# A change to a kernel

A Trainium2 kernel in raw Bass. Each change is traced through the code before it is run; then its result is given, and at the end why.

## The inputs

From the reference program:

~~~python
kernel_name = 'mk_seq_preln_d1_jaxref_r8_32d78f'
~~~

The reference program's inputs, by name, type and shape:

~~~text
L0_attn_inputs: float32 [8, 512, 128]
L0_attn_ln1_g: float32 [128]
L0_attn_ln1_b: float32 [128]
L0_attn_Wq: float32 [128, 16, 8]
L0_attn_Wk: float32 [128, 16, 8]
L0_attn_Wv: float32 [128, 16, 8]
L0_attn_Whq: float32 [16, 8, 32]
L0_attn_Whk: float32 [16, 8, 32]
L0_attn_Wo: float32 [16, 8, 128]
L0_attn_ln2_g: float32 [128]
L0_attn_ln2_b: float32 [128]
L0_attn_W1: float32 [128, 512]
L0_attn_b1: float32 [512]
L0_attn_W2: float32 [512, 128]
L0_attn_b2: float32 [128]
L0_ffn_wqkv: float32 [2, 128, 1536]
L0_ffn_q_scale: float32 [2, 64]
L0_ffn_k_scale: float32 [2, 64]
L0_ffn_wo: float32 [2, 512, 128]
L0_ffn_ln_g: float32 [2, 128]
L0_ffn_ln_b: float32 [2, 128]
L0_ffn_w1: float32 [2, 128, 682]
L0_ffn_b1: float32 [2, 682]
L0_ffn_w2: float32 [2, 341, 128]
L0_ffn_b2: float32 [2, 128]
~~~

## The kernel

This version passes the check below. Parts that the changes do not touch are left out, as marked.

~~~python
from contextlib import ExitStack
import numpy as np
import concourse.bass as bass
from concourse import mybir
ALU = mybir.AluOpType
ACT = mybir.ActivationFunctionType
AX = mybir.AxisListType
F32 = mybir.dt.float32
F16 = mybir.dt.float16
BF16 = mybir.dt.bfloat16
P = 128
B, S, D = 8, 512, 128
DEPTH = 2
TPB = S // P
NT = B * TPB
H, DH, NB = 16, 8, 32
MLP = 512
SHIFT = 64.0
# ... lines 19 to 22 left out
LEAD_PREP = 49
TILE_SLOTS = 8
FIRST_STEP, LAST_STEP = -10, 18
FIRST_SLOT = FIRST_STEP - LEAD_PREP
# ... lines 27 to 46 left out
def tile_at_step(n, step):
    return every(n + LEAD_PREP - step, TILE_SLOTS, NT)
# ... lines 49 to 57 left out
                          (late, "xn", tile_at_step(n, -8))):
# ... lines 59 to 61 left out
STACK_PARTS = ((1, 0), (0, 0), (1, 1), (0, 1))
# ... lines 63 to 76 left out
def build(nc, a, debug=None):
    with ExitStack() as ctx:
# ... lines 79 to 81 left out
        X = sb("X", [P, NT, D])
        Z = sb("Z", [P, NT, D])
        R1 = sb("R1", [P, NT])
# ... lines 85 to 123 left out
        for side in range(2):
# ... lines 125 to 144 left out
    w = {"ident": sb("ident", [P, P]), "w1": sb("w1", [P, MLP]), "w2": sb("w2", [P, MLP // P, D]),
         "b1": sb("b1", [P, MLP // P]), "ln2": sb("ln2", [P, 2]), "b2_rows": sb("b2_rows", [P, D])}
# ... lines 147 to 173 left out
def store_tokens(nc, a, src):
    with nc.semaphore("stored") as stored, nc.Block() as block:
        @block.sync
        def _(sp):
            sp.dma_start(a["out"].rearrange("b (t p) d -> p (b t) d", p=P), src[:]).then_inc(stored, 16)
            sp.wait_ge(stored, 16)
def clustered_attention(nc, a, X, Z, R1, stats, mlp_loads):
    with ExitStack() as ctx:
# ... lines 182 to 185 left out
        def sem(name):
            return a["semaphores"].enter_context(nc.semaphore(name))
        ident = sb("ident", [P, P])
        ident16 = sb("ident16", [P, P], F16)
        w_qkv = sb("w_qkv", [P, 3, D])
        w_qT = sb("w_qT", [P, 2, D])
        w_hash = sb("w_hash", [P, 2, H * NB])
        w_cl = sb("w_cl", [P, 2, H * NB])
        w_o = sb("w_o", [P, D])
        ln1 = sb("ln1", [P, 2])
        xn = sb("xn", [P, 2, D])
        xnT = sb("xnT", [P, 2, P])
        qkv = sb("qkv", [P, 2, 3, D])
        cl = sb("cl", [P, 2, 2, H * NB])
        cl_max = sb("cl_max", [P, 2, 2, H])
        cl_half = sb("cl_half", [P, 2, H, NB // 2])
        cl_quarter = sb("cl_quarter", [P, 2, H, NB // 4])
        cl_sum = sb("cl_sum", [P, 2, H])
        cl_inv = sb("cl_inv", [P, 2, H])
        stack_tok = sb("stack_tok", [P, 2, H, P], F16)
        stack = sb("stack", [P, 2, 2, H, S], F16)
        v_pad = sb("v_pad", [P, 2, TPB, H, 32])
# ... lines 208 to 213 left out
        att_tok = sb("att_tok", [P, TPB, H, DH])
        att_T = sb("att_T", [P, S])
        scores_ps = ps("scores_ps", [P, 2, S])
        max_ps = ps("max_ps", [P, 2, S])
        heads_ps = ps("heads_ps", [P, S])
        bench_ps = ps("bench", [P, BENCH_BANKS, S])
        in_stats = sb("in_stats", [P, NT, 6])
        moments = sb("in_moments", [P, NT, 2])
# ... lines 222 to 232 stand in the diff
        r0_done, r0_sq_done, var1_done = sem("in_r0_done"), sem("in_r0_sq_done"), sem("in_var1_done")
# ... lines 234 to 239 stand in the diff
        xn_made = sem("xn_made")
        xnT_made = sem("xnT_made")
        qkv_made = sem("qkv_made")
        cl_max_made = [sem(f"cl_max_made{side}") for side in range(2)]
        cl_sub_made = [sem(f"cl_sub_made{side}") for side in range(2)]
        cl_exp_made = [sem(f"cl_exp_made{side}") for side in range(2)]
        cl_half_made = [sem(f"cl_half_made{side}") for side in range(2)]
        cl_quarter_made = [sem(f"cl_quarter_made{side}") for side in range(2)]
        cl_sum_made = [sem(f"cl_sum_made{side}") for side in range(2)]
        cl_inv_made = [sem(f"cl_inv_made{side}") for side in range(2)]
        cl_share_made = [sem(f"cl_share_made{side}") for side in range(2)]
        hi_made = [sem(f"hi_made{side}") for side in range(2)]
        lo_made = [sem(f"lo_made{side}") for side in range(2)]
        v_made = sem("v_made")
        stack_made = {(side, half): sem(f"stack_made_{side}{half}") for side, half in STACK_PARTS}
# ... lines 255 to 267 left out
        def pairs(ap):
            return ap.rearrange("p (a e) n -> p a e n", e=2)
        def in_stack(side, features, at, width, copies):
            runs = [[width, copies], [1, width]] if copies > 1 else [[1, width]]
            return bass.AP(stack_tok[:].tensor, side * H * P + (96 if features else 0) + at,
                           [[2 * H * P, P], [2 * P, H // 2], [32 if features else P + 32, 2]] + runs)
        def inverse_of(side):
            return cl_inv[:, side, :].unsqueeze(2).to_broadcast([P, H, NB])
        def features_of(x, side):
# ... lines 277 to 290 stand in the diff
                step, x = before(use)
                if step == "xn":
                    pe.wait_ge(xnT_made, x + 1)
                elif step == "qkv":
                    pe.wait_ge(qkv_made, x + 1)
                elif step in ("clq", "clk"):
                    pe.wait_ge(cl_sub_made[step == "clk"], x + 1)
                elif step == "heads_out":
                    pe.wait_ge(att_made, x + 1)
                elif step == "att_t":
                    pe.wait_ge(att_T_made, x + 1)
                elif step == "proj":
                    pe.wait_ge(proj_added, x + 1)
                elif step == "shift":
# ... lines 305 to 310 left out
                    pe.wait_ge(exp_made, u)
                for i in range(2):
                    h = 4 * g + 2 * pr + i
                    mm = nc.tensor.matmul(scores_ps[:, i, :], stack[:, par, 1, h, kt * P:(kt + 1) * P],
                                          stack[:, par, 0, h, :], start=True, stop=True)
                mm.then_inc(scored, 1)
# ... lines 317 to 322 stand in the diff
                elif g == 0 and qt == 3:
                    pe.wait_ge(stack_made[0, 0], 16 * (last + 1))
                elif g == 2 and w == 0:
                    pe.wait_ge(stack_made[1, 1], 16 * (last + 1))
                    pe.wait_ge(stack_made[0, 1], 16 * (last + 1))
                if u > 0:
                    pe.wait_ge(max_made, u)
                for e in range(2):
                    rows = slice(FEATURES[e], FEATURES[e] + 3 * DH)
# ... lines 332 to 348 left out
            def fill_bench(use):
# ... lines 350 to 353 left out
                if step == "xn":
                    pe.wait_ge(xn_made, x + 1)
                    mm = nc.tensor.transpose(bench[:, 0:P], xn[:, x % 2, :], ident[:])
                elif step == "qkv":
                    pe.wait_ge(xnT_made, x + 1)
                    if x == 0:
                        pe.wait_ge(w_cl_made, 1)
                    mm = nc.tensor.matmul(bench[:, 0:3 * D], xnT[:, x % 2, :],
                                          w_qkv[:].rearrange("p a b -> p (a b)"), start=True, stop=True)
# ... lines 363 to 367 left out
                elif step == "heads_out":
                    pe.wait_ge(heads_moved, x + 1)
                    for qt in range(TPB):
                        mm = nc.tensor.transpose(bench[:, qt * P:(qt + 1) * P],
                                                 heads_raw[:, qt * P:(qt + 1) * P], ident[:])
                elif step == "att_t":
                    pe.wait_ge(att_made, 4 * (x + 1))
                    for qt in range(TPB):
                        mm = nc.tensor.transpose(bench[:, qt * P:(qt + 1) * P],
                                                 att_tok[:, qt].rearrange("p h f -> p (h f)"), ident[:])
                elif step == "proj":
                    pe.wait_ge(att_T_made, x + 1)
                    for qt in range(TPB):
                        mm = nc.tensor.matmul(bench[:, qt * D:(qt + 1) * D],
                                              att_T[:, qt * P:(qt + 1) * P], w_o[:],
                                              start=True, stop=True)
                elif step == "shift":
                    pe.wait_ge(shift_made, x + 1)
                    for qt in range(TPB):
                        mm = nc.tensor.transpose(bench16[0:4, qt * P:(qt + 1) * P],
                                                 shift_tok[:, qt], ident16[:])
# ... lines 389 to 397 left out
                if s["scores"] is not None:
                    make_scores(s["scores"])
                for use in late:
                    fill_bench(use)
            over_slots(slot)
        @block.vector
# ... lines 404 to 433 stand in the diff
            def cluster_max(x, side):
                scores = filled(("clq", "clk")[side], x).rearrange("p (h n) -> p h n", n=NB)
                nc.vector.tensor_reduce(cl_max[:, x % 2, side, :], scores, AX.X,
                                        ALU.max).then_inc(cl_max_made[side], 1)
            def cluster_subtract(x, side):
                scores = filled(("clq", "clk")[side], x).rearrange("p (h n) -> p h n", n=NB)
                dve.wait_ge(cl_max_made[side], x + 1)
                if x >= 2:
                    dve.wait_ge(lo_made[side], x - 1)
                nc.vector.tensor_tensor(
                    cl[:, x % 2, side].rearrange("p (h n) -> p h n", n=NB), scores,
                    cl_max[:, x % 2, side, :].unsqueeze(2).to_broadcast([P, H, NB]),
                    ALU.subtract).then_inc(cl_sub_made[side], 1)
            def invert_sum(x, side):
                dve.wait_ge(cl_sum_made[side], x + 1)
                if x >= 1:
# ... lines 450 to 484 stand in the diff
                dve.wait_ge(inv_made, x + 1)
                if x % 4 == 0 and x // 4 > 0:
                    dve.wait_ge(att_T_made, x // 4)
                nc.vector.tensor_tensor(att_tok[:, :, 4 * (x % 4):4 * (x % 4) + 4, :],
                                        v[:, :, :, 0:DH],
                                        inv_sum[:].unsqueeze(3).to_broadcast([P, TPB, 4, DH]),
                                        ALU.mult).then_inc(att_made, 1)
            def add_projection(x):
                zz = Z[:, x * TPB:(x + 1) * TPB, :]
                nc.vector.tensor_tensor(zz, filled("proj", x).rearrange("p (t d) -> p t d", d=D), zz,
                                        ALU.add).then_inc(proj_added, 1)
            def token_stats(x):
                dve.wait_ge(proj_added, x + 1)
                for t in range(x * TPB, (x + 1) * TPB):
                    nc.vector.bn_stats(stats[:, t, :], Z[:, t, :])
            def row_maxima(u):
                w, grp = u % UNITS, u // UNITS
                dve.wait_ge(max_scored, u + 1)
                nc.vector.tensor_reduce(row_max[:, grp % 2, w // 2, :, w % 2], max_ps[:], AX.X,
                                        ALU.max).then_inc(max_made, 1)
            def slot(n):
                s = streams(n)
# ... lines 507 to 516 stand in the diff
                    add_projection(s["proj"])
                if s["stats"] is not None:
                    token_stats(s["stats"])
                if s["max"] is not None:
                    row_maxima(s["max"])
            over_slots(slot)
# ... lines 523 to 540 stand in the diff
                act.wait_ge(bench_filled, BENCH_ORDER[(step, x)] + 1)
                return bench_ps[:, bank_of((step, x)), :]
            def exponentiate(u):
                c, pr = u // 2, u % 2
                act.wait_ge(scored, u + 1)
                if c >= 4:
                    act.wait_ge(pv_made, c - 3)
                nc.scalar.activation(prob[:, c % 4, 2 * pr:2 * pr + 2, :], scores_ps[:],
                                     ACT.Exp, scale=1.0 / LOGIT_SCALE).then_inc(exp_made, 1)
            def turn_input(x):
                nc.scalar.activation(xnT[:, x % 2, :], filled("xn", x)[:, 0:P], ACT.Identity,
                                     bias=ln1[:, 1:2], scale=ln1[:, 0:1]).then_inc(xnT_made, 1)
            def take_qkv(x):
                bench = filled("qkv", x)
                if x >= 2:
                    act.wait_ge(v_made, x - 1)
                    act.wait_ge(lo_made[0], x - 1)
                    act.wait_ge(lo_made[1], x - 1)
                nc.scalar.activation(qkv[:, x % 2].rearrange("p a b -> p (a b)"), bench[:, 0:3 * D],
                                     ACT.Copy).then_inc(qkv_made, 1)
            def shift_tokens(grp):
# ... lines 562 to 564 left out
                nc.scalar.activation(shift_tok[:], row_max[:, grp % 2].rearrange("p q e j -> p q (e j)"), ACT.Copy,
                                     scale=1.0 / SHIFT).then_inc(shift_made, 1)
            def shift_rows(x):
                bench = filled("shift", x)
                if x > 0:
                    act.wait_ge(shift_placed, 32 * x)
                nc.scalar.activation(shift_row[:], bench.bitcast(F16)[0:4, 0:S], ACT.Copy).then_inc(shift_row_made, 1)
            def cluster_exp(x, side):
                act.wait_ge(cl_sub_made[side], x + 1)
                e = cl[:, x % 2, side]
# ... lines 575 to 582 stand in the diff
                    shift_rows(s["shift"])
# ... lines 584 to 589 stand in the diff
                    if g > 0:
                        act.wait_ge(att_made, g)
                    nc.scalar.activation(heads_raw[:], heads_ps[:], ACT.Copy).then_inc(heads_moved, 1)
                if tile_at_step(n, 3) is not None:
                    take_qkv(tile_at_step(n, 3))
                if tile_at_step(n, -7) is not None:
                    turn_input(tile_at_step(n, -7))
                if s["att_t"] is not None:
                    nc.scalar.activation(att_T[:], filled("att_t", s["att_t"]), ACT.Copy).then_inc(att_T_made, 1)
# ... lines 599 to 601 left out
        @block.gpsimd
        def _(pool):
            nc.gpsimd.memset(stack_tok[:], 0.0).then_inc(cleared, 1)
            nc.gpsimd.memset(v_pad[:], 0.0).then_inc(cleared, 1)
            pool.wait_ge(cleared, 2)
            for e in range(2):
# ... lines 608 to 621 stand in the diff
                b, t = x // TPB, x % TPB
                pool.wait_ge(qkv_made, x + 1)
                if b >= 2:
                    pool.wait_ge(pv_made, 16 * (b - 2) + 13 + t)
                nc.gpsimd.tensor_copy(v_pad[:, b % 2, t, :, 0:DH],
                                       qkv[:, x % 2, 2].rearrange("p (h f) -> p h f", f=DH)).then_inc(v_made, 1)
            def halve(x, side):
                e, half = share_of(x, side), cl_half[:, side]
                pool.wait_ge(cl_exp_made[side], x + 1)
                if x >= 1:
# ... lines 632 to 648 stand in the diff
                nc.gpsimd.tensor_copy(in_stack(side, 1, (0, DH)[side], DH, 2),
                                      feat.unsqueeze(3).to_broadcast([P, H // 2, 2, 2, DH])).then_inc(hi_made[side], 1)
            def take_rest(x, side):
                pool.wait_ge(hi_made[side], x + 1)
                nc.gpsimd.tensor_tensor(in_stack(side, 0, (2 * NB, 0)[side], NB, 1), pairs(share_of(x, side)),
                                        in_stack(side, 0, NB, NB, 1), ALU.subtract)
# ... lines 655 to 677 stand in the diff
                    row, h = FEATURES[e] + 3 * DH, 4 * (g % 4) + e
                    sp.dma_start(stack[row:row + 1, g // 4 % 2, 0, h:h + 3:2, :],
                                 shift_row[2 * e:2 * e + 2, :]).then_inc(shift_placed, 16)
            def turn_stack(x, side, half):
                b, t = x // TPB, x % TPB
                sp.wait_ge(lo_made[side], x + 1)
                if t == 0 and b >= 2:
                    sp.wait_ge(scored, SLOTS * (b - 2) + 16 * (half + 1))
                sp.dma_start_transpose(stack[:, b % 2, side, 8 * half:8 * half + 8, t * P:(t + 1) * P],
                                       stack_tok[:, side, 8 * half:8 * half + 8, :].rearrange("p h c -> p (h c)")
                                       ).then_inc(stack_made[side, half], 16)
            def slot(n):
                if streams(n)["shift"] is not None:
                    place_shift(streams(n)["shift"])
                for step, (side, half) in zip((12, 14, 16, 18), STACK_PARTS):
                    if tile_at_step(n, step) is not None:
                        turn_stack(tile_at_step(n, step), side, half)
# ... lines 695 to 700 left out
def mlp_and_turn(nc, a, X, Z, stats, weights, next_loads, XT):
    MC = MLP // P
    with ExitStack() as ctx:
# ... lines 704 to 707 left out
        def sem(name):
            return a["semaphores"].enter_context(nc.semaphore("mlp_" + name))
        ident, w1, w2, b1, ln2, b2_rows = (weights[x] for x in ("ident", "w1", "w2", "b1", "ln2", "b2_rows"))
        eps_in, eps_out = sb("eps_in", [P, 1]), sb("eps_out", [P, 1])
        moments = sb("moments", [P, NT, 2])
        dev, inv_dev, minus_mean = sb("dev", [P, NT]), sb("inv_dev", [P, NT]), sb("minus_mean", [P, NT])
# ... lines 714 to 728 left out
        moments_done, dev_done, inv_done, shift_done = sem("moments"), sem("dev"), sem("inv"), sem("shift")
# ... lines 730 to 737 left out
        def tiles(buf, b):
# ... lines 739 to 745 left out
        def _(sp):
            for dst, src in next_loads:
                sp.dma_start(dst, src).then_inc(loaded, 16)
            sp.wait_ge(loaded, 16 * len(next_loads))
        @block.vector
        def _(dve):
            nc.vector.memset(eps_in[:], 1e-6)
            nc.vector.memset(eps_out[:], 1e-5)
            for t in range(NT):
                nc.vector.bn_aggr(moments[:, t, :], stats[:, t, :]).then_inc(moments_done, 1)
            dve.wait_ge(dev_done, 1)
            nc.vector.reciprocal(inv_dev[:], dev[:]).then_inc(inv_done, 1)
            dve.wait_ge(inv_done, 1)
            nc.vector.scalar_tensor_tensor(out=minus_mean[:], in0=moments[:, :, 0], scalar=-1.0, in1=inv_dev[:],
                                           op0=ALU.mult, op1=ALU.mult).then_inc(shift_done, 1)
            def slot(n):
# ... lines 762 to 767 left out
                nc.vector.tensor_tensor(tiles(X, b), o_ps[:, par].rearrange("p (t d) -> p t d", d=D),
                                        base[:, par], ALU.add).then_inc(added, 1)
                dve.wait_ge(added, b + 1)
                for t in range(TPB):
                    nc.vector.bn_stats(out_stats[:, par, t], X[:, b * TPB + t, :]).then_inc(out_stats_done, 1)
# ... lines 773 to 775 left out
                for t in range(TPB):
                    nc.vector.bn_aggr(out_moments[:, par, t], out_stats[:, par, t]).then_inc(out_moments_done, 1)
# ... lines 778 to 780 left out
                nc.vector.reciprocal(out_inv[:, par], out_dev[:, par]).then_inc(out_inv_done, 1)
# ... lines 782 to 787 left out
        def _(pool):
            def slot(n):
# ... lines 790 to 794 left out
                nc.gpsimd.tensor_tensor(base[:, b % 2], tiles(X, b), tiles(Z, b), ALU.add).then_inc(base_half, 1)
                pool.wait_ge(base_half, b + 1)
                nc.gpsimd.tensor_tensor(base[:, b % 2], base[:, b % 2],
                                        b2_rows[:].unsqueeze(1).to_broadcast([P, TPB, D]),
                                        ALU.add).then_inc(base_made, 1)
            run(pool, slot)
        @block.scalar
        def _(act):
            act.wait_ge(moments_done, NT)
            nc.scalar.activation(dev[:], moments[:, :, 1], ACT.Sqrt, bias=eps_in[:]).then_inc(dev_done, 1)
            act.wait_ge(shift_done, 1)
            def centre(b):
                if b - 1 > 0:
                    act.wait_ge(turned, b - 1)
                for t in range(TPB):
                    T = b * TPB + t
                    ins = nc.scalar.activation(y[:, b % 2, t, :], Z[:, T, :], ACT.Identity,
                                               bias=minus_mean[:, T:T + 1], scale=inv_dev[:, T:T + 1])
                ins.then_inc(y_made, 1)
            def take_yT(b):
# ... lines 815 to 817 left out
                nc.scalar.activation(yT[:, b % 2, :], t_ps[:], ACT.Identity, bias=ln2[:, 1:2],
                                     scale=ln2[:, 0:1]).then_inc(yT_made, 1)
            def hidden(b, c):
# ... lines 821 to 823 left out
                nc.scalar.activation(hid[:, b % 2, c, :], h_ps[:, c, :], ACT.Relu,
                                     bias=b1[:, c:c + 1]).then_inc(h_made, 1)
            def deviation(b):
# ... lines 827 to 829 left out
                nc.scalar.activation(out_dev[:, b % 2], out_moments[:, b % 2, :, 1], ACT.Sqrt,
                                     bias=eps_out[:]).then_inc(out_dev_done, 1)
            def normalise(b):
# ... lines 833 to 835 left out
                for t in range(TPB):
                    ins = nc.scalar.activation(w[:, b % 2, t, :], X[:, b * TPB + t, :], ACT.Identity,
                                               bias=out_shift[:, b % 2, t:t + 1], scale=out_inv[:, b % 2, t:t + 1])
                ins.then_inc(w_made, 1)
            def take_turned(b):
                act.wait_ge(out_turned, b + 1)
                nc.scalar.activation(XT[:, b, :], turn_ps[:], ACT.Copy).then_inc(XT_made, 1)
# ... lines 843 to 906 left out
LH, LD, WIN = 8, 64, 64
# ... lines 908 to 917 left out
REST = 10
def local_layers(nc, a, X, XT, C, weights):
    tag = "la_"
    with ExitStack() as ctx:
# ... lines 922 to 925 left out
        def sem(name):
            return a["semaphores"].enter_context(nc.semaphore(tag + name))
        ident, identb, band = weights["ident"], weights["identb"], weights["band"]
        mean_of = weights["mean_of"]
        wqkv, wo, rot = weights["wqkv"], weights["wo"], weights["rot"]
# ... lines 931 to 947 left out
        bias = sb("bias", [P, 2, LH])
# ... lines 949 to 956 left out
        eps, root = sb("eps", [P, 1]), sb("root", [P, TPB])
# ... lines 958 to 1057 left out
        def _(sp):
            def load_ffn(layer):
                if layer > 0:
                    sp.wait_ge(f_added, layer * B)
                for dst, src in weights["ffn_loads"](layer):
                    sp.dma_start(dst, src).then_inc(ffn_loaded, 16)
            def load_attention(layer):
                sp.wait_ge(v_made, layer * NT)
                sp.wait_ge(swap_made, 2 * layer * NT)
                sp.wait_ge(plain_made, layer * NT)
                sp.wait_ge(gained, layer * (TPB + 1))
                sp.wait_ge(m_filled, m_count(layer * B - 1, W0))
                for dst, src in weights["attention_loads"](layer):
                    sp.dma_start(dst, src).then_inc(attention_loaded, 16)
            load_ffn(0)
            def slot(n):
# ... lines 1074 to 1079 left out
                if f is not None and f >= BATCHES - B:
                    sp.wait_ge(out_added, f % B + 1)
                    sp.dma_start(out_tiles[:, f % B], X[:, f % B * TPB:(f % B + 1) * TPB, :]).then_inc(stored, 16)
                if T is None:
                    return
                sp.wait_ge(v_made, T + 1)
                at = T % RING_TILES
                sp.dma_start(v_back[64:P, at], v_own[0:64, at]).then_inc(v_moved[at], 16)
                if T % TPB < TPB - 1:
                    sp.dma_start(v_back[0:64, at + 1], v_own[64:P, at]).then_inc(v_moved[at + 1], 16)
            run(sp, slot)
            sp.wait_ge(stored, 16 * B)
# ... lines 1092 to 1301 left out
        def _(dve):
# ... lines 1303 to 1310 left out
            for at in range(0, RING_TILES, TPB):
                ins = nc.vector.memset(v_back[0:64, at], 0.0)
            ins.then_inc(ready, 1)
            def gain(layer):
                if layer > 0:
                    dve.wait_ge(attention_loaded, 16 * ATTENTION_LOADS * layer)
                for t in range(TPB):
                    nc.vector.tensor_tensor(rot[:, t], rot[:, t], weights["gains"][:], ALU.mult).then_inc(gained, 1)
                dve.wait_ge(gained, layer * (TPB + 1) + TPB)
                nc.vector.tensor_scalar(rot[:, :, 0], rot[:, :, 0], QK_SCALE, None, ALU.mult).then_inc(gained, 1)
# ... lines 1321 to 1323 left out
            def rotate(T, side):
# ... lines 1325 to 1329 left out
                src = ring_ps[:, r % 2, :].rearrange("p (h w f) -> p h w f", w=2, f=LD // 2)
                dst = swapped[:, side].rearrange("p (h w f) -> p h w f", w=2, f=LD // 2)
                for w in range(2):
                    sines = rot[:, t, side, 1, w * 32:(w + 1) * 32].unsqueeze(1).to_broadcast([P, LH, 32])
                    ins = nc.vector.tensor_tensor(dst[:, :, w, :], src[:, :, 1 - w, :], sines, ALU.mult)
                ins.then_inc(swap_made, 1)
            def norms(T):
# ... lines 1337 to 1340 left out
                nc.vector.tensor_reduce(sumsq[:, par], squares[:].rearrange("p s (h f) -> p (s h) f", f=LD),
                                        AX.X, ALU.add).then_inc(sum_made, 1)
# ... lines 1343 to 1346 left out
            def maxima(T):
# ... lines 1348 to 1354 left out
                nc.vector.tensor_tensor(bias[:, T % 2].rearrange("p (c e) -> p c e", e=2),
                                        neg_max[:, T % 2].rearrange("p (e c) -> p c e", e=2),
                                        inv[:, T % 4, 0:LH].rearrange("p (c e) -> p c e", e=2),
                                        ALU.mult).then_inc(bias_made, 1)
            def share(T, half):
                heads = slice(4 * half, 4 * half + 4)
                dve.wait_ge((exp_half, exp_made)[half], T + 1)
                nc.vector.reciprocal(inv_sum[:, heads], sums[:, T % 2, heads]).then_inc(inv_sum_made, 1)
# ... lines 1363 to 1365 left out
                nc.vector.tensor_tensor(prob[:, T % 2, heads], s_ps[:, heads],
                                        inv_sum[:, heads].unsqueeze(2).to_broadcast([P, 4, KEYS]),
                                        ALU.mult).then_inc(shared, 1)
# ... lines 1369 to 1387 left out
            def divide(f):
                c = batch_at(C, f)
                dve.wait_ge(spread, f + 1)
                nc.vector.tensor_tensor(c, spread_ps, c, ALU.mult).then_inc(divided, 1)
            def multiply(f, i):
# ... lines 1393 to 1397 left out
                nc.vector.scalar_tensor_tensor(out=prod[0:m, f % 2, i, :], in0=chunk_banks(j)[1][0:m],
                                               scalar=b1[0:m, 0, i:i + 1], in1=gate[0:m, j % 2, :],
                                               op0=ALU.add, op1=ALU.mult).then_inc(prod_made, 1)
            def add_products(f):
                dve.wait_ge(f_filled, f + 1)
                x = batch_at(XT, f)
                nc.vector.scalar_tensor_tensor(out=x, in0=f_ps, scalar=b2[:, 0:1], in1=x,
                                               op0=ALU.add, op1=ALU.add).then_inc(f_added, 1)
            def add_out(f):
                dve.wait_ge(x_turned, f % B + 1)
                x = X[:, f % B * TPB:(f % B + 1) * TPB, :]
                nc.vector.tensor_tensor(x, end_ps[:], x, ALU.add).then_inc(out_added, 1)
            def slot(n):
# ... lines 1411 to 1445 left out
                if b is not None:
                    dve.wait_ge(sh_made, 2 * (b + 1))
                    dve.wait_ge(m_filled, m_count(b, MEAN))
                    nc.vector.tensor_tensor(batch_at(C, b), shifted[:], m_ps[:],
                                            ALU.subtract).then_inc(c_made, 1)
                b = ended(n - 5)
                if b is not None:
                    x = batch_at(XT, b)
                    dve.wait_ge(m_filled, m_count(b, W0))
                    nc.vector.tensor_tensor(x, m_ps[:], x, ALU.add).then_inc(x_added, 1)
# ... lines 1456 to 1459 left out
        def _(act):
            nc.scalar.preload_act_table_set("natural_log_exp_and_others")
            act.wait_ge(ready, 1)
            def exps(T, e):
                for h in range(e, LH, 2):
                    ins = nc.scalar.activation(s_ps[:, place(h), :], s_ps[:, place(h), :], ACT.Exp,
                                               bias=bias[:, T % 2, h:h + 1], scale=inv[:, T % 4, h:h + 1],
                                               accum_out=sums[:, T % 2, place(h):place(h) + 1])
                return ins
            def take_raw(T, side):
# ... lines 1470 to 1474 left out
                nc.scalar.activation(raw[:, T % 2, side], ring_ps[:, r % 2, :], ACT.Copy).then_inc(raw_made, 1)
            def take_low(T):
# ... lines 1477 to 1479 left out
                nc.scalar.activation(probT[:, 0:4], pT_ps[:, 0:4], ACT.Copy).then_inc(pT_low, 1)
            def take_qT(T):
# ... lines 1482 to 1485 left out
                nc.scalar.activation(qT[:, T % 2].rearrange("p c q -> p (c q)"), ring_ps[:, r % 2, :],
                                     ACT.Copy).then_inc(qT_made, 1)
            def shift(b):
# ... lines 1489 to 1492 left out
                nc.scalar.activation(shifted[0:64, :], x[0:64, :], ACT.Copy).then_inc(sh_made, 1)
                nc.scalar.activation(shifted[64:P, 1:S], x[64:P, 0:S - 1], ACT.Copy).then_inc(sh_made, 1)
            def take_values(T):
# ... lines 1496 to 1499 left out
                nc.scalar.activation(v_own[:, T % RING_TILES],
                                     ring_ps[:, r % 2, :].rearrange("p (h f) -> p h f", f=LD),
                                     ACT.Copy).then_inc(v_made, 1)
            def inverse_norms(T):
# ... lines 1504 to 1510 left out
                nc.scalar.activation(inv[:, T % 4], lnsq[:, T % 2], ACT.Exp, bias=half_ln[:],
                                     scale=-0.5).then_inc(seed_made, 1)
            def take_gate(f, i):
# ... lines 1514 to 1517 left out
                nc.scalar.activation(gate[0:m, j % 2, :], chunk_banks(j)[0][0:m], ACT.Gelu,
                                     bias=b1[0:m, 1, i:i + 1]).then_inc(gate_made, 1)
            def take_hn(f):
# ... lines 1521 to 1525 left out
                nc.scalar.activation(hn[:, f % 2, :], batch_at(C, f), ACT.Identity,
                                     scale=ln[:, 0:1], bias=ln[:, 1:2]).then_inc(hn_made, 1)
# ... lines 1528 to 1580 left out
        def _(pool):
            pool.wait_ge(ready, 1)
            def polish(T):
                at = T % 4
                pool.wait_ge(seed_made, T + 1)
                nc.gpsimd.tensor_tensor(newton[:], inv[:, at], inv[:, at], ALU.mult).then_inc(nt1, 1)
                pool.wait_ge(nt1, T + 1)
                nc.gpsimd.tensor_tensor(newton[:], newton[:], sumsq[:, T % 2], ALU.mult).then_inc(nt2, 1)
# ... lines 1589 to 1642 left out
def rotary_tables():
# ... lines 1644 to 1649 left out
    scale = (base[None, :] ** power[:, None]).astype(np.float32)
# ... lines 1651 to 1673 left out
~~~

## The check

Each version is built for the chip and then run in the instruction-level simulator with its race detector on. The run must end, and the outputs must be finite and agree with the reference within bounds. A version can fail by a data race, a semaphore race, a deadlock, NaN or inf, wrong values, a read of memory that it has not written, or a refusal by the build. The simulator fills memory that was never written with NaN and refuses most reads of bytes that still belong to an earlier tile. The race detector takes semaphore waits and drains, with what follows from them, as order. Queue order serves between TensorE's matmuls and transposes, except in the row-tile case below; on another engine it does not order a compute instruction's write after an earlier compute instruction's read, whatever the distance. It also counts as data races, when nothing orders them, two engines on one PSUM bank and 32-partition quadrant, reads included; two matmuls from different row tiles of one tiling mode into one bank and quadrant; and two Pool instructions in which different Q7 cores both read or both write the same 16 partitions, the cores being counted from each operand's start partition. A wait on an engine's compute instruction covers its earlier compute instructions. Most reads of SBUF or PSUM bytes last written under another tensor's name are refused, padding included.

## Change 1, to the kernel above

~~~diff
--- before.py
+++ after.py
@@ -222,11 +222,11 @@
         dev, r0, var1 = sb("in_dev", [P, NT]), sb("in_r0", [P, NT]), sb("in_var1", [P, NT])
         dev1, minus_mean = sb("in_dev1", [P, NT]), sb("in_minus_mean", [P, NT])
         eps = sb("in_eps", [P, 2])
-        loads = [(ident[:], a["ident"]), (ident16[:], a["ident16"]),
-                 (w_qkv[:, 0, :], a["wq"]), (w_qkv[:, 1, :], a["wk"]), (w_qkv[:, 2, :], a["wv"]),
-                 (w_qT[:, 0, :], a["wqT"]), (w_qT[:, 1, :], a["wkT"]),
-                 (w_hash[:, 0, :], a["whq"]), (w_hash[:, 1, :], a["whk"]),
-                 (w_o[:], a["wo"]), (ln1[:, 0:1], a["ln1_g"]), (ln1[:, 1:2], a["ln1_b"])] + mlp_loads
+        fold_loads = [(w_qT[:, 0, :], a["wqT"]), (w_qT[:, 1, :], a["wkT"]),
+                      (w_hash[:, 0, :], a["whq"]), (w_hash[:, 1, :], a["whk"])]
+        loads = [(ident[:], a["ident"]), (ln1[:, 0:1], a["ln1_g"]), (ln1[:, 1:2], a["ln1_b"]),
+                 (w_qkv[:, 0, :], a["wq"]), (w_qkv[:, 1, :], a["wk"]), (w_qkv[:, 2, :], a["wv"])]
+        late_loads = [(ident16[:], a["ident16"]), (w_o[:], a["wo"])] + mlp_loads
         loaded = [sem(f"in_loaded{b}") for b in range(B)]
         stats_done, moments_done, eps_set = sem("in_stats_done"), sem("in_moments_done"), sem("in_eps_set")
         dev_done, dev1_done = sem("in_dev_done"), sem("in_dev1_done")
@@ -234,6 +234,7 @@
         r1_done, minus_mean_done = sem("in_r1_done"), sem("in_minus_mean_done")
         first_z_made, z_made = sem("first_z_made"), sem("z_made")
         w_loaded, folded, w_cl_made = sem("w_loaded"), sem("folded"), sem("w_cl_made")
+        fold_loaded, late_loaded = sem("fold_loaded"), sem("late_loaded")
         cleared, constants_set = sem("cleared"), sem("constants_set")
         bench_filled = sem("bench_filled")
         proj_added = sem("proj_added")
@@ -277,14 +278,15 @@
             return pairs(qkv[:, x % 2, side].rearrange("p (h f) -> p h f", f=DH))
         def share_of(x, side):
             return cl[:, x % 2, side].rearrange("p (h n) -> p h n", n=NB)
-        def skipped(side):
-            return TPB if side == 0 else 0
+        REST = slice(TPB, NT)
+        FIRST = slice(0, TPB)
         @block.tensor
         def _(pe):
-            pe.wait_ge(w_loaded, 16 * len(loads))
+            pe.wait_ge(fold_loaded, 16 * len(fold_loads))
             for i in range(2):
                 nc.tensor.matmul(max_ps[:, i, :], w_qT[:, i, :], w_hash[:, i, :],
                                  start=True, stop=True).then_inc(folded, 1)
+            pe.wait_ge(w_loaded, 16 * len(loads))
             def bench_is_free(use):
                 if before(use) is None:
                     return
@@ -317,6 +319,8 @@
             def make_max_scores(u):
                 b, g, w = u // SLOTS, u // UNITS % 4, u % UNITS
                 pair, qt, last = 2 * g + w % 2, w // 2, b * TPB + TPB - 1
+                if u == 0:
+                    pe.wait_ge(late_loaded, 16 * len(late_loads))
                 if g == 0 and w == 0:
                     pe.wait_ge(stack_made[1, 0], 16 * (last + 1))
                     pe.wait_ge(stack_made[0, 0], 16 * last)
@@ -404,30 +408,35 @@
         def _(dve):
             nc.vector.memset(eps[:, 0:1], 1e-5)
             nc.vector.memset(eps[:, 1:2], 1e-6).then_inc(eps_set, 1)
-            for b in range(B):
+            def input_stats(b):
                 dve.wait_ge(loaded[b], 16)
-                for t in range(b * TPB, (b + 1) * TPB):
-                    nc.vector.bn_stats(in_stats[:, t, :], X[:, t, :]).then_inc(stats_done, 1)
-                    if t:
-                        dve.wait_ge(stats_done, t)
-                        nc.vector.bn_aggr(moments[:, t - 1, :], in_stats[:, t - 1, :])
-            dve.wait_ge(stats_done, NT)
-            nc.vector.bn_aggr(moments[:, NT - 1, :], in_stats[:, NT - 1, :]).then_inc(moments_done, 1)
-            dve.wait_ge(moments_done, 1)
-            dve.wait_ge(dev_done, 1)
-            nc.vector.reciprocal(r0[:], dev[:]).then_inc(r0_done, 1)
-            dve.wait_ge(r0_done, 1)
-            nc.vector.tensor_tensor(var1[:], r0[:], r0[:], ALU.mult).then_inc(r0_sq_done, 1)
-            dve.wait_ge(r0_sq_done, 1)
-            nc.vector.tensor_tensor(var1[:], var1[:], moments[:, :, 1], ALU.mult).then_inc(var1_done, 1)
-            nc.vector.scalar_tensor_tensor(out=minus_mean[:], in0=moments[:, :, 0], scalar=-1.0, in1=r0[:],
-                                           op0=ALU.mult, op1=ALU.mult).then_inc(minus_mean_done, 1)
-            for t in range(TPB):
-                ins = nc.vector.tensor_scalar(Z[:, t, :], X[:, t, :], moments[:, t, 0:1], r0[:, t:t + 1],
+                for T in range(b * TPB, (b + 1) * TPB):
+                    nc.vector.bn_stats(in_stats[:, T, :], X[:, T, :]).then_inc(stats_done, 1)
+                for T in range(b * TPB, (b + 1) * TPB):
+                    dve.wait_ge(stats_done, T + 1)
+                    ins = nc.vector.bn_aggr(moments[:, T, :], in_stats[:, T, :])
+                ins.then_inc(moments_done, 1)
+            def input_variance(part, tiles):
+                dve.wait_ge(dev_done, part + 1)
+                nc.vector.reciprocal(r0[:, tiles], dev[:, tiles]).then_inc(r0_done, 1)
+                dve.wait_ge(r0_done, part + 1)
+                nc.vector.tensor_tensor(var1[:, tiles], r0[:, tiles], r0[:, tiles], ALU.mult).then_inc(r0_sq_done, 1)
+                dve.wait_ge(r0_sq_done, part + 1)
+                dve.wait_ge(moments_done, (1, B)[part])
+                nc.vector.tensor_tensor(var1[:, tiles], var1[:, tiles], moments[:, tiles, 1],
+                                        ALU.mult).then_inc(var1_done, 1)
+            def input_scale(part, tiles):
+                dve.wait_ge(dev1_done, part + 1)
+                nc.vector.reciprocal(R1[:, tiles], dev1[:, tiles]).then_inc(r1_done, 1)
+            input_stats(0)
+            input_variance(0, FIRST)
+            for T in range(TPB):
+                ins = nc.vector.tensor_scalar(Z[:, T, :], X[:, T, :], moments[:, T, 0:1], r0[:, T:T + 1],
                                               ALU.subtract, ALU.mult)
             ins.then_inc(first_z_made, 1)
-            dve.wait_ge(dev1_done, 1)
-            nc.vector.reciprocal(R1[:], dev1[:]).then_inc(r1_done, 1)
+            input_scale(0, FIRST)
+            for b in range(1, 4):
+                input_stats(b)
             def filled(step, x):
                 dve.wait_ge(bench_filled, BENCH_ORDER[(step, x)] + 1)
                 return bench_ps[:, bank_of((step, x)), :]
@@ -450,35 +459,26 @@
                     dve.wait_ge(cl_share_made[side], x)
                 nc.vector.reciprocal(cl_inv[:, side, :], cl_sum[:, side, :]).then_inc(cl_inv_made[side], 1)
             def cluster_sum(x, side):
-                dve.wait_ge(cl_quarter_made[side], x + 1 - skipped(side))
-                nc.vector.tensor_reduce(cl_sum[:, side, :], cl_quarter[:, side], AX.X,
-                                        ALU.add).then_inc(cl_sum_made[side], 1)
+                if x < TPB:
+                    dve.wait_ge(cl_exp_made[side], x + 1)
+                    nc.vector.tensor_reduce(cl_sum[:, side, :], share_of(x, side), AX.X,
+                                            ALU.add).then_inc(cl_sum_made[side], 1)
+                else:
+                    dve.wait_ge(cl_quarter_made[side], x + 1 - TPB)
+                    nc.vector.tensor_reduce(cl_sum[:, side, :], cl_quarter[:, side], AX.X,
+                                            ALU.add).then_inc(cl_sum_made[side], 1)
                 invert_sum(x, side)
-            def whole_query_chain(x):
+            def query_share(x):
+                cluster_sum(x, 0)
                 share = share_of(x, 0)
-                dve.wait_ge(cl_exp_made[0], x + 1)
-                nc.vector.tensor_reduce(cl_sum[:, 0, :], cl[:, x % 2, 0].rearrange("p (h n) -> p h n", n=NB), AX.X,
-                                        ALU.add).then_inc(cl_sum_made[0], 1)
-                invert_sum(x, 0)
                 dve.wait_ge(cl_inv_made[0], x + 1)
                 nc.vector.tensor_tensor(share, share, inverse_of(0), ALU.mult).then_inc(cl_share_made[0], 1)
-                if x >= 1:
-                    dve.wait_ge(stack_made[0, 0], 16 * x)
-                    dve.wait_ge(stack_made[0, 1], 16 * x)
-                else:
-                    dve.wait_ge(constants_set, 1)
-                feat = features_of(x, 0)
-                dve.wait_ge(qkv_made, x + 1)
-                for copy in range(2):
-                    nc.vector.tensor_copy(in_stack(0, 1, copy * DH, DH, 1), feat)
-                dve.wait_ge(cl_share_made[0], x + 1)
-                for copy in range(2):
-                    ins = nc.vector.tensor_copy(in_stack(0, 0, copy * NB, NB, 1), pairs(share))
-                ins.then_inc(hi_made[0], 1)
+            def query_rest(x):
                 dve.wait_ge(hi_made[0], x + 1)
-                nc.vector.tensor_tensor(in_stack(0, 1, 2 * DH, DH, 1), feat, in_stack(0, 1, DH, DH, 1), ALU.subtract)
-                nc.vector.tensor_tensor(in_stack(0, 0, 2 * NB, NB, 1), pairs(share), in_stack(0, 0, NB, NB, 1),
-                                        ALU.subtract).then_inc(lo_made[0], 1)
+                nc.vector.tensor_tensor(in_stack(0, 1, 2 * DH, DH, 1), features_of(x, 0), in_stack(0, 1, DH, DH, 1),
+                                        ALU.subtract)
+                nc.vector.tensor_tensor(in_stack(0, 0, 2 * NB, NB, 1), pairs(share_of(x, 0)),
+                                        in_stack(0, 0, NB, NB, 1), ALU.subtract).then_inc(lo_made[0], 1)
             def heads_out(x):
                 v = filled("heads_out", x).rearrange("p (q j f) -> p q j f", q=TPB, j=4)
                 nc.vector.reciprocal(inv_sum[:], v[:, :, :, DH]).then_inc(inv_made, 1)
@@ -507,10 +507,23 @@
                 for step, task, side in ((5, cluster_max, 1), (6, cluster_subtract, 1), (7, cluster_max, 0),
                                          (8, cluster_subtract, 0), (9, cluster_sum, 1), (11, cluster_sum, 0)):
                     x = tile_at_step(n, step)
-                    if x is not None and task == cluster_sum and side == 0 and x < TPB:
-                        whole_query_chain(x)
-                    elif x is not None:
+                    if x is not None and (task != cluster_sum or side == 1 or x >= TPB):
                         task(x, side)
+                    if task == cluster_subtract and side == 0 and x == 0:
+                        for b in range(4, B):
+                            input_stats(b)
+                for x in range(TPB):
+                    if x == tile_at_step(n, 11 if x == TPB - 1 else 16):
+                        query_share(x)
+                    if x == tile_at_step(n, 12 if x == TPB - 1 else 18):
+                        query_rest(x)
+                if tile_at_step(n, 8) == 1:
+                    input_variance(1, REST)
+                    nc.vector.scalar_tensor_tensor(out=minus_mean[:, REST], in0=moments[:, REST, 0], scalar=-1.0,
+                                                   in1=r0[:, REST], op0=ALU.mult, op1=ALU.mult
+                                                   ).then_inc(minus_mean_done, 1)
+                if tile_at_step(n, 9) == 1:
+                    input_scale(1, REST)
                 if s["heads_out"] is not None:
                     heads_out(s["heads_out"])
                 if s["proj"] is not None:
@@ -523,18 +536,47 @@
         @block.scalar
         def _(act):
             act.wait_ge(eps_set, 1)
-            act.wait_ge(moments_done, 1)
-            nc.scalar.activation(dev[:], moments[:, :, 1], ACT.Sqrt, bias=eps[:, 0:1]).then_inc(dev_done, 1)
+            def input_dev(part, tiles):
+                act.wait_ge(moments_done, (1, B)[part])
+                nc.scalar.activation(dev[:, tiles], moments[:, tiles, 1], ACT.Sqrt, bias=eps[:, 0:1]
+                                     ).then_inc(dev_done, 1)
+            def input_dev1(part, tiles):
+                act.wait_ge(var1_done, part + 1)
+                nc.scalar.activation(dev1[:, tiles], var1[:, tiles], ACT.Sqrt, bias=eps[:, 1:2]
+                                     ).then_inc(dev1_done, 1)
+            input_dev(0, FIRST)
+            input_dev1(0, FIRST)
             act.wait_ge(w_loaded, 16 * len(loads))
             nc.scalar.activation(w_qkv[:, 0, :], w_qkv[:, 0, :], ACT.Copy, scale=LOGIT_SCALE * float(DH) ** -0.5)
-            act.wait_ge(var1_done, 1)
-            nc.scalar.activation(dev1[:], var1[:], ACT.Sqrt, bias=eps[:, 1:2]).then_inc(dev1_done, 1)
             act.wait_ge(folded, 2)
             for i in range(2):
                 ins = nc.scalar.activation(w_cl[:, i, :], max_ps[:, i, :], ACT.Copy)
             ins.then_inc(w_cl_made, 1)
-            act.wait_ge(minus_mean_done, 1)
+            def scale_input(x):
+                if x == 0:
+                    act.wait_ge(first_z_made, 1)
+                    act.wait_ge(r1_done, 1)
+                if x >= 2:
+                    act.wait_ge(xnT_made, x - 1)
+                nc.scalar.activation(xn[:, x % 2, :], Z[:, x, :], ACT.Copy, scale=R1[:, x:x + 1]
+                                     ).then_inc(xn_made, 1)
+            def leading_part(x, side):
+                act.wait_ge(cl_share_made[side], x + 1)
+                act.wait_ge(qkv_made, x + 1)
+                if x >= 1:
+                    act.wait_ge(stack_made[side, 0], 16 * x)
+                    act.wait_ge(stack_made[side, 1], 16 * x)
+                else:
+                    act.wait_ge(constants_set, 1)
+                share, feat = pairs(share_of(x, side)), features_of(x, side)
+                nc.scalar.activation(in_stack(side, 0, (0, NB)[side], NB, 2),
+                                     share.unsqueeze(3).to_broadcast([P, H // 2, 2, 2, NB]), ACT.Copy)
+                nc.scalar.activation(in_stack(side, 1, (0, DH)[side], DH, 2),
+                                     feat.unsqueeze(3).to_broadcast([P, H // 2, 2, 2, DH]), ACT.Copy
+                                     ).then_inc(hi_made[side], 1)
             def standardise(t):
+                if t == TPB:
+                    act.wait_ge(minus_mean_done, 1)
                 nc.scalar.activation(Z[:, t, :], X[:, t, :], ACT.Identity, bias=minus_mean[:, t:t + 1],
                                      scale=r0[:, t:t + 1]).then_inc(z_made, 1)
             def filled(step, x):
@@ -575,8 +617,10 @@
                 nc.scalar.activation(e, e, ACT.Exp).then_inc(cl_exp_made[side], 1)
             def slot(n):
                 s = streams(n)
-                if 0 <= n - FIRST_SLOT - 4 < NT - TPB:
-                    standardise(n - FIRST_SLOT - 4 + TPB)
+                if tile_at_step(n, -10) is not None and tile_at_step(n, -10) < TPB:
+                    scale_input(tile_at_step(n, -10))
+                if 0 <= n - FIRST_SLOT - 28 < NT - TPB:
+                    standardise(n - FIRST_SLOT - 28 + TPB)
                 if s["exp"] is not None:
                     exponentiate(s["exp"])
                 if s["shift"] is not None:
@@ -584,6 +628,15 @@
                 for step, side in ((6, 1), (9, 0)):
                     if tile_at_step(n, step) is not None:
                         cluster_exp(tile_at_step(n, step), side)
+                if tile_at_step(n, 9) == 1:
+                    input_dev(1, REST)
+                for x in range(TPB):
+                    if x == tile_at_step(n, 11):
+                        leading_part(x, 1)
+                    if x == tile_at_step(n, 12 if x == TPB - 1 else 17):
+                        leading_part(x, 0)
+                if tile_at_step(n, 9) == 1:
+                    input_dev1(1, REST)
                 if s["out"] is not None:
                     g = s["out"]
                     act.wait_ge(pv_made, 4 * (g + 1))
@@ -608,14 +661,11 @@
                 nc.gpsimd.memset(stack_tok[:, 1, e::2, FEATURES[e] + 24:FEATURES[e] + 25], -SHIFT)
             nc.gpsimd.memset(v_pad[:, :, :, :, DH:DH + 1], 1.0).then_inc(constants_set, 1)
             pool.wait_ge(constants_set, 1)
-            pool.wait_ge(r1_done, 1)
             def scale_input(x):
-                if x < TPB:
-                    pool.wait_ge(first_z_made, 1)
-                else:
-                    pool.wait_ge(z_made, x + 1 - TPB)
-                if x >= 2:
-                    pool.wait_ge(xnT_made, x - 1)
+                if x == TPB:
+                    pool.wait_ge(r1_done, 2)
+                pool.wait_ge(z_made, x + 1 - TPB)
+                pool.wait_ge(xnT_made, x - 1)
                 nc.gpsimd.tensor_scalar(xn[:, x % 2, :], Z[:, x, :], R1[:, x:x + 1], None,
                                         ALU.mult).then_inc(xn_made, 1)
             def place_values(x):
@@ -632,17 +682,18 @@
                     pool.wait_ge(cl_sum_made[side], x)
                 nc.gpsimd.tensor_tensor(half, e[:, :, 0:NB // 2], e[:, :, NB // 2:NB],
                                         ALU.add).then_inc(cl_half_made[side], 1)
-                pool.wait_ge(cl_half_made[side], x + 1 - skipped(side))
+                pool.wait_ge(cl_half_made[side], x + 1 - TPB)
                 nc.gpsimd.tensor_tensor(cl_quarter[:, side], half[:, :, 0:NB // 4], half[:, :, NB // 4:NB // 2],
                                         ALU.add).then_inc(cl_quarter_made[side], 1)
             def take_share(x, side):
                 share = share_of(x, side)
                 pool.wait_ge(cl_inv_made[side], x + 1)
                 nc.gpsimd.tensor_tensor(share, share, inverse_of(side), ALU.mult).then_inc(cl_share_made[side], 1)
+                if x < TPB:
+                    return
                 pool.wait_ge(cl_share_made[side], x + 1)
-                if x >= 1:
-                    pool.wait_ge(stack_made[side, 0], 16 * x)
-                    pool.wait_ge(stack_made[side, 1], 16 * x)
+                pool.wait_ge(stack_made[side, 0], 16 * x)
+                pool.wait_ge(stack_made[side, 1], 16 * x)
                 share, feat = pairs(share), features_of(x, side)
                 nc.gpsimd.tensor_copy(in_stack(side, 0, (0, NB)[side], NB, 2),
                                       share.unsqueeze(3).to_broadcast([P, H // 2, 2, 2, NB]))
@@ -655,23 +706,30 @@
                 nc.gpsimd.tensor_tensor(in_stack(side, 1, (2 * DH, 0)[side], DH, 1), features_of(x, side),
                                         in_stack(side, 1, DH, DH, 1), ALU.subtract).then_inc(lo_made[side], 1)
             def slot(n):
-                if tile_at_step(n, -10) is not None:
+                if tile_at_step(n, -10) is not None and tile_at_step(n, -10) >= TPB:
                     scale_input(tile_at_step(n, -10))
                 if tile_at_step(n, 13) is not None:
                     place_values(tile_at_step(n, 13))
                 for step, task, side in ((8, halve, 1), (9, take_share, 1), (10, halve, 0), (10, take_rest, 1),
                                          (11, take_share, 0), (11, take_rest, 0)):
                     x = tile_at_step(n, step)
-                    if x is not None and not (side == 0 and x < TPB):
+                    if x is not None and (x >= TPB or side == 1 and task != halve):
                         task(x, side)
             over_slots(slot)
         @block.sync
         def _(sp):
             x_tiles = a["x"].rearrange("b (t p) d -> p b t d", p=P)
-            for b in range(B):
+            def load_input(b):
                 sp.dma_start(X[:, b * TPB:(b + 1) * TPB, :], x_tiles[:, b]).then_inc(loaded[b], 16)
+            load_input(0)
+            for dst, src in fold_loads:
+                sp.dma_start(dst, src).then_inc(fold_loaded, 16)
             for dst, src in loads:
                 sp.dma_start(dst, src).then_inc(w_loaded, 16)
+            for b in range(1, B):
+                load_input(b)
+            for dst, src in late_loads:
+                sp.dma_start(dst, src).then_inc(late_loaded, 16)
             def place_shift(g):
                 sp.wait_ge(shift_row_made, g + 1)
                 for e in range(2):
~~~

### Trace

1. The hunks in order.
- Loads: split into `fold_loads` (4), `loads` (6) and `late_loads` (`ident16`, `w_o`, MLP weights), with new semaphores `fold_loaded` and `late_loaded`.
- Names: `skipped` goes; `REST = slice(4, 32)` and `FIRST = slice(0, 4)` come.
- Tensor: it waits `fold_loaded`, folds, then waits `w_loaded`; `late_loaded` is waited at `u == 0`.
- Vector: input statistics are per batch, with variance and scale in two parts. `whole_query_chain` is split into `query_share` and `query_rest`, at new steps.
- Scalar: gains `input_dev`, `input_dev1`, `scale_input` for tiles 0-3 and `leading_part`; `standardise` moves 24 slots later.
- Pool: drops those pieces for tiles 0-3.
- Sync: the load order changes.

2. Slot numbering. FIRST_SLOT is -59. With m = n + 59, tile x at step s falls at m = 8x + s + 10 (the body of `every` is left out; its call implies this).

3. Are the weights present at every reader? The fold reads `w_qT` and `w_hash` after all 64 counts of `fold_loaded`. `ident`, `w_qkv` and `ln1` follow `w_loaded` at 96 on both Tensor and Scalar. The scaling of `w_qkv` precedes `w_cl_made` on Scalar, and Tensor waits for that at qkv tile 0. `ident16` serves the shift transposes and `w_o` the projection; both come after `make_max_scores(0)`, whose wait is the full count. The MLP weights ride on the same count, and their readers stand in a later function. Each wait is for a full total, as the Trainium skill's DMA page demands.

4. First statistics. `input_stats(0)` waits `stats_done` T+1 before each `bn_aggr`, and the last one increments `moments_done` to 1. Scalar's `input_dev(0)` waits for 1. Vector waits `dev_done` 1, `r0_done` 1, `r0_sq_done` 1 and `moments_done` 1 before its dependent operations. These explicit waits matter, since the skill's Vector page says queue position does not make same-engine read-after-write safe. Z tiles 0-3 then have `r0` and `moments` ready. `first_z_made` and `r1_done` 1 gate Scalar's `scale_input(0)`.

5. Second part: can it lock? Batches 1-3 run before the slots and 4-7 at Vector m=18, so `moments_done` reaches 8. Vector m=26 runs `cluster_subtract(1,0)` and `query_share(0)`, then waits `dev_done` 2. Scalar gives that at m=27, a slot later. Before it there, Scalar runs `cluster_exp(1,0)`, which needs `cl_sub_made[0]` 2, already issued in Vector m=26. No cycle. Scalar then does `leading_part(0,0)`, needing `cl_share_made[0]` 1 (Vector m=26, also earlier), and `input_dev1(1, REST)`, needing `var1_done` 2. Vector m=27 waits `dev1_done` 2. All are reached.

6. `standardise(4)` is at m=28 and waits `minus_mean_done`, from Vector m=26. That increment also covers `r0`, and transitively the loads of X. Tile t is standardised at m=24+t, while Pool's `scale_input(t)` is at 8t: 28 against 32 for the first, 55 against 248 for the last. Columns 0-3 of `minus_mean` stay unwritten, but nothing printed reads them.

7. Two engines now increment `xn_made`. Can Pool's fifth arrive among Scalar's four? Pool tile 4 waits `z_made` 1; Scalar issued that at m=28, after `scale_input(3)` at m=24, so the count is already 4. Overwriting `xn[:, 0]` waits `xnT_made` 3, which follows Tensor's read of tile 2. Ordered.

8. Side 1, tiles 0-3. Pool shares at 8x+19, Scalar leads at 8x+21, and Pool's `take_rest` at 8x+20 blocks on `hi_made[1]`. Of Pool's side-1 work on the same tile, Scalar needs only the earlier `cl_share_made[1]`. Tile 1 leads at m=29 and wants `stack_made[1,1]` 16. Sync issues that transpose after (0,0) of tile 0, which waits `lo_made[0]` 1 from Vector m=28, which waits Scalar's `leading_part(0,0)` at m=27. The chain descends. Tile 3 at m=45 needs Vector m=44 likewise.

9. Side 0: share, lead and rest are at 26/27/28, 34/35/36, 42/43/44 and, for tile 3, 45/46/46. Take tile 3: `cluster_exp(3,0)` is at m=43, and `stack_made[0,1]` 48 follows `query_rest(2)` at m=44. `take_qkv(2)` at m=29 wants `lo_made[0]` 1 (m=28); `take_qkv(4)` at m=45 wants 3 (m=44). `cluster_subtract(2,0)` at m=34 wants 1, and `cluster_subtract(4,0)` at m=50 wants 3. All are available.

10. Does `cluster_sum(x,1)` overwrite `cl_sum` while the preceding reciprocal reads it? The Pool quarter wait that used to cover it is gone for x<4. The new wait is `cl_exp_made[1]` x+1. Scalar's exp is at 8x+16, behind `leading_part(x-1,1)` at 8x+13, which waited `cl_share_made[1]` x; Pool had waited `cl_inv_made[1]` x for that. So the reciprocal is finished. On side 0, `query_share(x-1)` waited `cl_inv_made[0]` itself.

11. Does the in-place share race with the sum? The reduction must finish before `cl_sum_made`, then the inverse, then the multiply. `cl_inv` is rewritten only after `cl_share_made[side]` x. Scalar's reads of `cl` and `qkv` finish before `hi_made`, and `lo_made` follows on both sides. `cluster_subtract` and `take_qkv` wait on `lo_made`.

12. Handover to Pool at tile 4. `halve(4, side)` increments `cl_half_made` to 1, matching `x + 1 - TPB`; the quarter count matches in `cluster_sum`. Pool's fifth `hi_made[1]` follows `take_rest(3,1)`, which waited for 4. On side 0 it follows `cl_inv_made[0]` 5, issued after Vector's `query_rest(3)` waited `hi_made[0]` 4. `cl_share_made[0]` and `lo_made[0]` hand over in the same order, so no increments mix.

13. Constants. Scalar's first write to `stack_tok` waits `constants_set`, and Pool's memsets precede it. Vector and Pool rest writes follow `hi_made`. Side 0 and side 1 occupy disjoint bytes.

14. Operand form. `leading_part` gives ACTIVATE an output with free dims [8, 2, 2, 32] and a source with a zero-step broadcast. The skill's SBUF page describes a 4-D tensor layout for operands, with partitions counted separately. It does not say whether ACTIVATE carries the full layout. fp16 output goes to SBUF, not PSUM, so the write-dtype rule is not touched. Values match the former copies: fp16 rounding, then what was stored subtracted from the original to give the remainder.

15. Space is nearly unchanged. Two semaphores are added; the total cannot be formed because declarations are left out.

16. Weighing: no race, count mismatch or cycle emerged. The riskiest new access is the write of `cl_sum` without the Pool quarter wait, closed by `act.wait_ge(cl_share_made[side], x + 1)` ahead of the next exp. The remaining doubt is the builder's acceptance of the four-dim ACTIVATE. The forecast is a pass.

Verdict before the run: it passes the check (chance of passing: 75 in 100).

### Result

The version passed the check. It also gave the right result on a Trainium2 chip.

## Why change 1 passed

A near version deadlocked:

~~~text
DeadlockException: Deadlock detected!
simulate(): machine quiescent with 15 timeline(s) still parked — deadlock:
  Core 0: DVE waits for ACT, ACT waits for PL, PL waits for DVE.
  Core 0: DVE is stuck at I-3296 (Reciprocal, kernel.py:421): in_dev_done (Sem111) is 1 and must be >= 2. ACT I-4751 (Activation, kernel.py:541) would add 1, but comes 4 instructions after I-4747, where ACT is stuck.
  Core 0: ACT is stuck at I-4747 (EventSemaphore, just before kernel.py:572): cl_share_made0 (Sem146) is 0 and must be >= 1. PL I-6276 (TensorTensor, kernel.py:690) would add 1, but comes 30 instructions after I-6225, where PL is stuck; 31 more instructions would add to it.
[cut]
~~~

From that version to this one:

~~~diff
--- before.py
+++ after.py
@@ -513,9 +513,4 @@
                         for b in range(4, B):
                             input_stats(b)
-                    if task == cluster_subtract and side == 0 and x == 1:
-                        input_variance(1, REST)
-                        nc.vector.scalar_tensor_tensor(out=minus_mean[:, REST], in0=moments[:, REST, 0], scalar=-1.0,
-                                                       in1=r0[:, REST], op0=ALU.mult, op1=ALU.mult
-                                                       ).then_inc(minus_mean_done, 1)
                 for x in range(TPB):
                     if x == tile_at_step(n, 11 if x == TPB - 1 else 16):
@@ -523,4 +518,9 @@
                     if x == tile_at_step(n, 12 if x == TPB - 1 else 18):
                         query_rest(x)
+                if tile_at_step(n, 8) == 1:
+                    input_variance(1, REST)
+                    nc.vector.scalar_tensor_tensor(out=minus_mean[:, REST], in0=moments[:, REST, 0], scalar=-1.0,
+                                                   in1=r0[:, REST], op0=ALU.mult, op1=ALU.mult
+                                                   ).then_inc(minus_mean_done, 1)
                 if tile_at_step(n, 9) == 1:
                     input_scale(1, REST)
@@ -629,4 +629,6 @@
                     if tile_at_step(n, step) is not None:
                         cluster_exp(tile_at_step(n, step), side)
+                if tile_at_step(n, 9) == 1:
+                    input_dev(1, REST)
                 for x in range(TPB):
                     if x == tile_at_step(n, 11):
@@ -635,5 +637,4 @@
                         leading_part(x, 0)
                 if tile_at_step(n, 9) == 1:
-                    input_dev(1, REST)
                     input_dev1(1, REST)
                 if s["out"] is not None:
~~~

The easiest place to break is the second statistics part, threaded between Vector and Scalar at m=26 and m=27. `input_variance(1, REST)` waits for `dev_done` 2, which comes only from Scalar's `input_dev(1, REST)`.

In the near version, Vector made that wait inside the task loop, ahead of `query_share(0)` in the same slot. Scalar had `leading_part(0, 0)` ahead of `input_dev(1, REST)`, and it waits for `cl_share_made[0]` 1, which `query_share(0)` gives. The message shows both ends: DVE stuck at the Reciprocal with `in_dev_done` at 1, and ACT stuck at I-4747 with `cl_share_made0` at 0, 4 instructions before I-4751. It names PL I-6276 as the adder. By the code, PL's first side-0 share is tile 4's, so the missing first increment is that of `query_share(0)`, behind the stuck DVE.

The passing version puts the variance after the `query_share` loop and `input_dev(1, REST)` before the `leading_part` loop. Either move alone would seem to break this cycle; not run. The rule, from the code and the message, is that an engine stopped at a wait issues nothing behind it. `moments_done` 8 is no obstacle: batches 4 to 7 are issued at m=18.

The trace in hindsight. The forecast was right. Step 5 decided it: it followed `dev_done` 2 to Scalar m=27 and found `cl_share_made[0]` 1 already issued at Vector m=26, the dependency that was circular in the near version. It did not stress that the order within slots m=26 and m=27 carries the result, and step 16 named the `cl_sum` write as riskiest. Step 2 rested on the left-out body of `every`. The pass settles step 14's doubt that the build would accept the broadcast ACTIVATE operands, and step 15's open space total.

To carry over. When work with a cross-engine wait is slotted into two in-order instruction streams, compare the order inside the same slot: the producer of what the other engine awaits must stand ahead of the wait for that engine's reply.
